# A change to a kernel

A Trainium2 kernel in raw Bass. Each change is traced through the code before it is run; then its result is given, and at the end why.

## The inputs

The reference program's inputs, by name, type and shape:

~~~text
L0_attn_x: float32 [8, 512, 256]
L0_attn_w_down_q: float32 [128, 256]
L0_attn_w_down_kv: float32 [128, 256]
L0_attn_w_up_q: float32 [1024, 128]
L0_attn_w_up_k: float32 [1024, 128]
L0_attn_w_up_v: float32 [1024, 128]
L0_attn_w_out: float32 [256, 1024]
L0_attn_ln_scale: float32 [256]
L0_attn_ln_bias: float32 [256]
L0_ffn_w1: float32 [1024, 256]
L0_ffn_b1: float32 [1024]
L0_ffn_w2: float32 [256, 1024]
L0_ffn_b2: float32 [256]
L1_attn_Wq: float32 [256, 256]
L1_attn_Wk: float32 [256, 256]
L1_attn_Wv: float32 [256, 256]
L1_attn_Wo: float32 [256, 256]
L1_ffn_Wg: float32 [256, 8]
L1_ffn_bg: float32 [8]
L1_ffn_W1: float32 [8, 256, 1024]
L1_ffn_b1: float32 [8, 1024]
L1_ffn_W2: float32 [8, 1024, 256]
L1_ffn_b2: float32 [8, 256]
~~~

## The kernel

This version passes the check below. Parts that the changes do not touch are left out, as marked.

~~~python
from contextlib import ExitStack
import numpy as np
import concourse.bass as bass
from concourse import mybir
F32 = mybir.dt.float32
F32R = mybir.dt.float32r
ALU = mybir.AluOpType
ACT = mybir.ActivationFunctionType
AX = mybir.AxisListType
P = 128
B, S, D = 8, 512, 256
T = B * S
NT = S // P
KC = D // P
H0, DH = 16, 64
NP = H0 // 2
FF = 1024
MC = FF // P
H1, DE = 16, 16
NE = 8
TT = T // P
TILE = 256
TB = TILE // P
# ... lines 24 to 30 stand in the diff
PE, DVE, ACTE, POOL = range(WORKERS)
class Stage:
    def __init__(self, nc, ctx, name):
        self.nc, self.ctx, self.name = nc, ctx, name
# ... lines 35 to 37 left out
    def sb(self, name, shape, dt=F32):
        return self.ctx.enter_context(self.nc.sbuf_tensor(f"{self.name}_{name}", shape, dt))
    def bank(self, name, shape=(P, 512)):
        return self.ctx.enter_context(self.nc.psum_tensor(f"{self.name}_{name}", list(shape), F32))
    def lasting(self, name):
        return self.ctx.enter_context(self.nc.semaphore(f"{self.name}_{name}"))
    def sem(self, name):
        s = self.lasting(name)
        self.cleared.append(s)
        return s
    def meet(self, eng, worker):
        eng.sem_inc(self.arrived, 1)
        eng.wait_ge(self.go[worker], 1)
        eng.sem_clear(self.go[worker])
    def lead(self, eng, workers=WORKERS):
        eng.wait_ge(self.arrived, workers)
        for s in self.cleared:
            eng.sem_clear(s)
        eng.sem_clear(self.arrived)
        for go in self.go[:workers]:
            eng.sem_inc(go, 1)
def product(nc, out, l_hi, l_lo, r_hi, r_lo, start, stop, **kw):
    nc.tensor.matmul(out, l_lo, r_hi, start=start, stop=False, **kw)
    nc.tensor.matmul(out, l_hi, r_lo, start=False, stop=False, **kw)
    return nc.tensor.matmul(out, l_hi, r_hi, start=False, stop=stop, **kw)
def layer_norm(nc, dve, x, out, stats, mean_var, var_eps, std, rstd, shift, ready, done, root_done):
    sem, n = done
# ... lines 65 to 71 left out
    nc.vector.tensor_scalar(var_eps, mean_var[:, :, 1], EPS, None, ALU.add).then_inc(sem, 1)
# ... lines 73 to 78 left out
    for t in range(tiles):
        nc.vector.tensor_scalar(out[:, t, :], x[:, t, :], rstd[:, t:t + 1], shift[:, t:t + 1],
                                ALU.mult, ALU.add).then_inc(sem, 1)
# ... lines 82 to 88 left out
def stage_f(nc, x, w1_rows, w1_t, w2_t, b1, b2, wd_t, ln_sb, ident_d, part, latents):
    with ExitStack() as ctx:
        st = Stage(nc, ctx, "f")
        sb, bank, sem = st.sb, st.bank, st.sem
        ident = sb("ident", [P, P])
        ones = sb("ones", [P, P])
        b1_c = sb("b1_c", [P, MC])
        b2_row = sb("b2_row", [P, D])
# ... lines 97 to 112 left out
        xT_hi = sb("xT_hi", [P, KC, S], F32R)
# ... lines 114 to 127 left out
        pU = [bank(f"pU{i}") for i in range(3)]
        pY = [bank(f"pY{i}", (P, 2, D)) for i in range(2)]
        loaded = st.lasting("loaded")
        ident_in = st.lasting("ident_in")
# ... lines 132 to 156 left out
        y_done = sem("y_done")
# ... lines 158 to 160 left out
        with nc.Block() as block:
            @block.sync
            def _(sp):
                def one(sp, b, more):
                    sp.wait_ge(stored, 16)
                    sp.sem_clear(stored)
                    sp.sem_inc(out_free, 1)
# ... lines 168 to 173 left out
                    sp.dma_start(tokens(part, b), out[:]).then_inc(stored, 16)
# ... lines 175 to 177 left out
                sp.dma_start(ident[:], ident_d).then_inc(ident_in, 16)
# ... lines 179 to 181 left out
                sp.dma_start(b1_c[:], b1).then_inc(loaded, 16)
                sp.dma_start(b2_row[:], b2).then_inc(loaded, 16)
# ... lines 184 to 186 left out
                sp.sem_inc(stored, 16)
# ... lines 188 to 194 left out
            def _(pool):
# ... lines 196 to 199 left out
                nc.gpsimd.tensor_tensor(wd_lo[:], wd[:], wd_hi[:], ALU.subtract).then_inc(wd_split, 1)
                st.meet(pool, POOL)
                with pool.Fori(0, B) as b:
                    nc.gpsimd.tensor_tensor(base[:], x_t[:], xn[:], ALU.add).then_inc(base_done, 1)
                    for c in range(KC):
# ... lines 205 to 207 left out
                        nc.gpsimd.tensor_tensor(hT_lo[:, c, :], hT[:, c, :], hT_hi[:, c, :],
                                                ALU.subtract).then_inc(hT_split, 1)
                    pool.wait_ge(base_done, 1)
                    for t in range(NT):
                        nc.gpsimd.tensor_tensor(base[:, t, :], base[:, t, :], b2_row[:],
                                                ALU.add).then_inc(base_done, 1)
# ... lines 214 to 316 left out
            def _(pe):
# ... lines 318 to 323 left out
                def one(more):
# ... lines 325 to 335 left out
                    for i in range(2):
                        for c in range(KC):
                            cols = slice((2 * c + i) * P, (2 * c + i + 1) * P)
# ... lines 339 to 375 left out
GROUP = 4
def stage_a(nc, wq_t, wk_t, wv_t, wo_t, rope_c, rope_s, neg_blocks_d, ident_d, part, latents, inverses, x1):
    with ExitStack() as ctx:
        st = Stage(nc, ctx, "a")
        sb, sem = st.sb, st.lasting
        ident = sb("ident", [P, P])
        neg_blocks = sb("neg_blocks", [P, NT, P])
        ones = sb("ones", [P, P], F32R)
        row_of = sb("row_of", [P, GROUP, DH])
# ... lines 385 to 388 left out
        w_hi = {n: sb(f"w{n}_hi", [P, f], F32R) for n, (_, f) in names.items()}
        w_lo = {n: sb(f"w{n}_lo", [P, f], F32R) for n, (_, f) in names.items()}
# ... lines 391 to 393 left out
        w_split = sem("w_split")
# ... lines 395 to 418 left out
        with ExitStack() as ctx2:
            raw = {n: ctx2.enter_context(nc.sbuf_tensor(f"a_raw_{n}", [P, f], F32)) for n, (_, f) in names.items()}
# ... lines 421 to 453 left out
        RQ = 2
# ... lines 455 to 469 left out
        def number(*what):
            rounds[what] = len(rounds)
# ... lines 472 to 509 left out
        with nc.Block() as block:
# ... lines 511 to 561 left out
            def _(pe):
# ... lines 563 to 567 left out
                def queries_and_keys(u):
# ... lines 569 to 571 left out
                    cols = slice(P * p, P * p + P)
# ... lines 573 to 576 left out
                def values(b, half, i):
                    pair, done = begin("values", b, half, i)
                    pe.wait_ge(latents_in, 16 * (b + 1))
                    cols = slice(half * 512, half * 512 + 512)
                    for j in range(2):
                        ts = slice((2 * i + j) * P, (2 * i + j + 1) * P)
# ... lines 583 to 585 left out
                def scores(u, t):
                    pair, done = begin("max", u, t)
                    pe.wait_ge(qk_hi_done, u + 1)
                    for h in range(2):
                        rows = slice(64 * h, 64 * h + 64)
# ... lines 591 to 598 left out
                def shifted(u, t):
# ... lines 600 to 605 left out
                    hi, lo = qk_hi[:, u % RQ, :, :], qk_lo[:, u % RQ, :, :]
                    for i, (k, q) in enumerate(((lo, hi), (hi, lo), (hi, hi))):
                        for h in range(2):
                            rows = slice(64 * h, 64 * h + 64)
# ... lines 610 to 612 left out
                    for h in range(2):
                        rows = slice(64 * h, 64 * h + 64)
# ... lines 615 to 637 left out
                def project_out(b, t):
                    pair, done = begin("out", b, t)
                    pe.wait_ge(norm_done, NP // 2 * (b + 1))
                    ts = slice(t * P, (t + 1) * P)
# ... lines 642 to 678 left out
            def _(dve):
# ... lines 680 to 697 left out
                def invert(g, half):
                    cols = slice(half * S // 2, (half + 1) * S // 2)
# ... lines 700 to 702 left out
                    nc.vector.reciprocal(inv[:, cols], pD[:, cols]).then_inc(inv_done, 1)
# ... lines 704 to 710 left out
                def add_out(b, t):
                    pair, read = wait_filled(dve, "out", b, t)
                    dve.wait_ge(part_in, 16 * (b + 1))
                    nc.vector.tensor_tensor(x_t[:, t, :], pair[:, 0, 0:D], x_t[:, t, :], ALU.add).then_inc(read, 1)
# ... lines 715 to 743 left out
            def _(act):
                def qk_high(u):
# ... lines 746 to 748 left out
                    nc.scalar.copy(qk_hi[:, u % RQ, :, :], by_cos[:, u % 2, :, :]).then_inc(qk_hi_done, 1)
                def values(b, half, i):
# ... lines 751 to 758 left out
                    act.sem_inc(read, 1)
                def take_values(u):
# ... lines 761 to 763 left out
                    nc.scalar.copy(att[:, u % RA, :], pA[:]).then_inc(att_out, 1)
# ... lines 765 to 784 left out
            def _(pool):
                def rope(u):
                    pool.wait_ge(swapped_in, 64 * (u + 1))
                    wait_read(pool, "qk", u)
                    nc.gpsimd.tensor_tensor(by_cos[:, u % 2, :, :], by_cos[:, u % 2, :, :], swapped[:],
                                            ALU.add).then_inc(rope_done, 1)
                def qk_low(u):
# ... lines 792 to 794 left out
                    nc.gpsimd.tensor_tensor(qk_lo[:, u % RQ, :, :], by_cos[:, u % 2, :, :], qk_hi[:, u % RQ, :, :],
                                            ALU.subtract).then_inc(qk_lo_done, 1)
                def add_up(u, t):
# ... lines 798 to 804 left out
                    nc.gpsimd.tensor_tensor(total[:, u % 2, :, :], before, pr[:, n % RP, :, :],
                                            ALU.add).then_inc(summed, 1)
# ... lines 807 to 819 left out
NC1 = KC
VG = D + NE
CL = 32
def stage_b(nc, wq_t, wk_t, wvg_t, wo_t, bg, own2_d, causal_d, blocks_d, before_d, ident_d,
            lower_d, ids_d, starts_d, thresholds_d, weights, x1, out, dens, invs, rows, dispatch):
# ... lines 825 to 831 stand in the diff
        before = sb("before", [P, NE, NE])
        bg_row = sb("bg_row", [P, NE])
        wo = sb("wo", [P, 4, D])
        names = {"q": (wq_t, KC * D), "k": (wk_t, KC * D), "v": (wvg_t, KC * VG)}
        w_hi = {n: sb(f"w{n}_hi", [P, f], F32R) for n, (_, f) in names.items()}
        w_lo = {n: sb(f"w{n}_lo", [P, f], F32R) for n, (_, f) in names.items()}
        raw = {n: sb(f"raw_{n}", [P, f]) for n, (_, f) in names.items()}
# ... lines 839 to 843 left out
        small = sb("small", [P, 4, NT])
        xT_hi = sb("xT_hi", [P, KC, S], F32R)
        xT_lo = sb("xT_lo", [P, KC, S], F32R)
# ... lines 847 to 856 stand in the diff
        den = sb("den", [P, 64])
        inv_rows = sb("inv_rows", [P, 4, S])
        lg = sb("lg", [P, NT, NE])
# ... lines 860 to 864 left out
        rank = sb("rank", [P, NT, NE])
# ... lines 866 to 874 left out
        slots = sb("slots", [P, 2, NT], mybir.dt.int32)
        pad = sb("pad", [P, TB, DW])
        thresholds = sb("thresholds", [P, NE, MAX_TRIPS - 1])
# ... lines 878 to 884 stand in the diff
        pS = st.bank("pS", (P, NC1, 8, CL))
        loaded = sem("loaded")
        w_split = sem("w_split")
# ... lines 888 to 904 left out
        o_done = sem("o_done")
# ... lines 906 to 913 left out
        gate_exp = sem("gate_exp")
        prior_step = sem("prior_step")
        slot_step = sem("slot_step")
# ... lines 917 to 922 stand in the diff
        def number(*what):
            rounds[what] = len(rounds)
        def number_slot(b, t):
            for c in range(NC1):
                if t < 3:
                    number("xqk"[t], b, c)
            if t == 3:
                for i in range(NT):
                    number("v", b, i)
                for c in range(NC1):
                    number("k_nat", b, c)
        for t in range(NT):
# ... lines 935 to 944 stand in the diff
        def wait_filled(eng, *what):
            n = rounds[what]
            eng.wait_ge(round_done[n % 2], n // 2 + 1)
            return pG[n % 2], round_read[n % 2]
        def wait_read(eng, *what):
            n = rounds[what]
            eng.wait_ge(round_read[n % 2], n // 2 + 1)
        with nc.Block() as block:
            @block.sync
            def _(sp):
# ... lines 955 to 958 left out
                def invert(b):
# ... lines 960 to 965 left out
                    sp.wait_ge(inv_out, 16 * (b + 1))
                    if b >= 1:
                        sp.wait_ge(norm_done, NT * b)
# ... lines 969 to 974 stand in the diff
                load(0)
                for n, (src, _) in names.items():
                    sp.dma_start(raw[n][:], src).then_inc(loaded, 16)
                for dst, src in ((ident, ident_d), (own2, own2_d), (causal, causal_d), (blocks, blocks_d),
                                 (before, before_d), (bg_row, bg), (wo, wo_t), (lower, lower_d), (ids, ids_d),
# ... lines 980 to 1000 stand in the diff
            def _(pe):
                def begin(*what):
                    n = rounds[what]
# ... lines 1004 to 1012 left out
                def project(w, b, out_c):
                    bank, done = begin(w, b, out_c)
                    wait_read(pe, "x", b, NC1 - 1)
                    for c in range(KC):
                        cols = slice(c * D + out_c * P, c * D + (out_c + 1) * P)
# ... lines 1018 to 1020 left out
                def values(b, t):
                    bank, done = begin("v", b, t)
                    ts = slice(t * P, (t + 1) * P)
                    for c in range(KC):
                        cols = slice(c * VG, (c + 1) * VG)
# ... lines 1026 to 1034 left out
                def scores(b, t):
                    n = NT * b + t
                    ts = slice(t * P, (t + 1) * P)
                    for c in range(NC1):
                        if t == 0:
                            wait_read(pe, "k", b, c)
                            pe.wait_ge(q_own_done, 2 * (NC1 * b + c + 1))
                        if n >= 1:
                            pe.wait_ge(masked, n)
                        for i in range(4):
                            rows = slice(32 * i, 32 * i + 32)
# ... lines 1046 to 1073 left out
                def weigh(b, t):
# ... lines 1075 to 1086 left out
                    last.then_inc(o_done, 1)
# ... lines 1088 to 1094 left out
                def rank(b):
                    bank, done = begin("rank", b)
                    pe.wait_ge(prior_step, (NT + 1) * (b + 1))
                    nc.tensor.matmul(bank[:, 0:NT * NE], lower[:], sel[:], start=True, stop=False)
                    nc.tensor.matmul(bank[:, 0:NT * NE], ones[:], prior[:, 0:NT, :], start=False, stop=True)
                    nc.tensor.matmul(bank[:, NT * NE:(NT + 1) * NE], ones[:], prior[:, NT, :], start=True,
                                     stop=True).then_inc(done, 1)
# ... lines 1102 to 1116 left out
                for b in range(B + 1):
                    for t in range(NT):
                        if b < B:
                            scores(b, t)
                            if t >= 1:
# ... lines 1122 to 1131 stand in the diff
                            for i in (2 * t - 4, 2 * t - 3):
                                project_out(b - 1, i)
            @block.vector
            def _(dve):
                def norm(b):
                    dve.wait_ge(x_in[b % RX], 16 * (b // RX + 1))
                    if b >= 2:
                        dve.wait_ge(sent[b % 2], 32 * NT * (b // 2))
                        wait_read(dve, "x", b - 2, NC1 - 1)
                    layer_norm(nc, dve, x_t[:, b % RX, :, :], xm[:, b % 2, :, 0:D], stats, mean_var, small[:, 0, :],
                               small[:, 1, :], small[:, 2, :], small[:, 3, :], None, (ln_step, LN_ALL * b), (root, b + 1))
                def x_low(b, c):
                    bank, read = wait_filled(dve, "x", b, c)
                    dve.wait_ge(xT_hi_done, NC1 * b + c + 1)
                    nc.vector.tensor_tensor(xT_lo[:, c, :], bank[:], xT_hi[:, c, :], ALU.subtract).then_inc(read, 1)
                def feature(w, b, c):
                    bank, read = wait_filled(dve, w, b, c)
                    dve.wait_ge(ex_done, 2 * NC1 * b + NC1 * (w == "k") + c + 1)
                    if b >= 2:
                        dve.wait_ge(o_done, NT * (b - 1))
                    nc.vector.scalar_tensor_tensor(out=(qT if w == "q" else kT)[:, b % 2, c, :], in0=bank[:], scalar=0.0,
                                                   in1=ex[:, c, :], op0=ALU.max, op1=ALU.add).then_inc(read, 1)
                def mask(b, t):
                    n = NT * b + t
                    if n >= 2:
                        dve.wait_ge(o_done, n - 1)
# ... lines 1158 to 1161 left out
                def take_state(b, t):
                    n = (NT - 1) * b + t
                    dve.wait_ge(state_done, n + 1)
                    if t == 0 and b >= 1:
                        dve.wait_ge(o_done, NT * (b - 1) + 2)
# ... lines 1167 to 1179 left out
                def normalise(b, t):
                    dve.wait_ge(inv_in, 64 * (b + 1))
                    ts = slice(t * P, (t + 1) * P)
                    nc.vector.tensor_tensor(o[:, b % 2, :, ts], o[:, b % 2, :, ts], inv_rows[:, :, ts],
                                            ALU.mult).then_inc(norm_done, 1)
                def add_out(b, t):
                    bank, read = wait_filled(dve, "out", b, t)
                    nc.vector.tensor_tensor(x_t[:, b % RX, t, :], bank[:, 0:D], x_t[:, b % RX, t, :],
                                            ALU.add).then_inc(read, 1)
                def over(m, shape):
                    return m[:].unsqueeze(2).to_broadcast(shape)
                def choose(b):
# ... lines 1192 to 1216 left out
                    step(9, nc.vector.tensor_tensor(more[:], more[:], same[:], ALU.add))
                    step(10, nc.vector.tensor_reduce(rank[:].rearrange("p t e -> p (t e)"), more[:], AX.X, ALU.add))
                    step(11, nc.vector.tensor_scalar(first[:], rank[:], 0.5, None, ALU.is_lt))
                    step(12, nc.vector.tensor_scalar(sel[:], rank[:], 1.5, None, ALU.is_lt))
                def count_tiles():
                    wait_read(dve, "rank", B - 1)
                    nc.vector.tensor_copy(counts[:], ranks[:, NT, :]).then_inc(counted, 1)
                    nc.vector.tensor_tensor(above[:], ranks[:, NT, :].unsqueeze(2).to_broadcast([P, NE, MAX_TRIPS - 1]),
                                            thresholds[:], ALU.is_gt).then_inc(counted, 1)
                    dve.wait_ge(counted, 2)
# ... lines 1227 to 1232 stand in the diff
                            x_low(b, c)
                        elif t < 3:
                            feature("xqk"[t], b, c)
                    if t == 3:
                        choose(b)
                norm(0)
                for i, n in enumerate(names):
                    dve.wait_ge(w_split, i + 1)
                    nc.vector.tensor_tensor(w_lo[n][:], raw[n][:], w_hi[n][:], ALU.subtract).then_inc(w_lo_done, 1)
# ... lines 1242 to 1244 left out
                for b in range(B + 1):
                    for t in range(NT):
# ... lines 1247 to 1250 left out
                        if b >= 1:
                            if t == 1:
                                invert(b - 1)
                            if t == 2:
                                for i in range(NT):
# ... lines 1256 to 1262 stand in the diff
                                add_out(b - 1, i)
                    if b + 2 < B:
                        norm(b + 2)
            @block.scalar
            def _(act):
# ... lines 1268 to 1270 left out
                def x_high(b, c):
# ... lines 1272 to 1274 left out
                    nc.scalar.copy(xT_hi[:, c, :], bank[:]).then_inc(xT_hi_done, 1)
# ... lines 1276 to 1285 left out
                def values(b, t):
                    bank, read = wait_filled(act, "v", b, t)
                    if b >= 2:
                        act.wait_ge(o_done, NT * (b - 1))
# ... lines 1290 to 1292 left out
                    nc.scalar.copy(v[:, b % 2, t, :, 0:DE], bank[:, 0:D].rearrange("p (h d) -> p h d", d=DE)).then_inc(read, 1)
# ... lines 1294 to 1302 left out
                def take_out(b, t):
                    act.wait_ge(o_done, NT * b + t + 1)
                    if b >= 2 and t == 0:
                        wait_filled(act, "out", b - 2, NT - 1)
                    nc.scalar.copy(o[:, b % 2, :, t * P:(t + 1) * P], pO[:]).then_inc(o_out, 1)
                def take_ranks(b):
                    bank, read = wait_filled(act, "rank", b)
                    if b >= 1:
                        act.wait_ge(slot_step, SLOT * b)
                    nc.scalar.copy(ranks[:], bank[:, 0:(NT + 1) * NE].rearrange("p (t e) -> p t e", e=NE)).then_inc(read, 1)
                def make(b, t):
# ... lines 1314 to 1318 left out
                    if t == 3:
                        for i in range(NT):
                            values(b, i)
                        for c in range(NC1):
# ... lines 1323 to 1326 left out
                for n in names:
                    nc.scalar.copy(w_hi[n][:], raw[n][:]).then_inc(w_split, 1)
                act.wait_ge(fills, 2)
                for t in range(NT):
                    make(0, t)
# ... lines 1332 to 1344 stand in the diff
                    nc.gpsimd.memset(dst[:], value).then_inc(fills, 1)
                nc.gpsimd.memset(xm[:, :, :, D:DW], 0.0).then_inc(fills, 1)
                pool.wait_ge(fills, 5)
                pool.wait_ge(loaded, 16 * (len(names) + 11))
                def own_queries(b):
                    for c in range(NC1):
# ... lines 1351 to 1356 left out
                def add_state(b, t):
                    pool.wait_ge(state_out, (NT - 1) * b + t + 1)
                    if b >= 1:
                        pool.wait_ge(o_done, NT * (b - 1) + t + 2)
                    if t == 2:
                        pool.wait_ge(state_sum, (NT - 2) * b + 1)
                    nc.gpsimd.tensor_tensor(state[:, t, :, :, :], state[:, t - 1, :, :, :], part[:],
                                            ALU.add).then_inc(state_sum, 1)
                def add_chosen(b):
                    pool.wait_ge(gate_step, GATE * (b + 1))
                    if b >= 1:
                        wait_read(pool, "rank", b - 1)
# ... lines 1369 to 1371 left out
                    for t in range(NT):
                        pool.wait_ge(prior_step, (NT + 1) * b + t + 1)
                        nc.gpsimd.tensor_tensor(prior[:, t + 1, :], prior[:, t, :], sel[:, t, :], ALU.add).then_inc(prior_step, 1)
                def find_slots(b):
                    wait_read(pool, "rank", b)
# ... lines 1377 to 1392 left out
                def send(b):
                    for t in range(NT):
                        for i in range(2):
                            pool.indirect_dma_start(out=rows, out_offset=bass.IndirectOffsetOnAxis(ap=slots[:, i, t:t + 1], axis=0),
                                                    in_=xm[:, b % 2, t, :], in_offset=None).then_inc(sent[b % 2], 16)
                nc.gpsimd.tensor_scalar(pad[:, :, D:D + 1], ids[:, 0:TB].unsqueeze(2), float(T), None, ALU.add).then_inc(fills, 1)
                pool.wait_ge(fills, 6)
                own_queries(0)
                for b in range(B):
                    add_chosen(b)
# ... lines 1403 to 1431 stand in the diff
        xT_lo = sb("xT_lo", [P, KC, TILE], F32R)
        h = sb("h", [P, RH, TILE])
        h_hi = sb("h_hi", [P, RH, TILE], F32R)
        h_lo = sb("h_lo", [P, RH, TILE], F32R)
        y = sb("y", [P, TB, D])
        ids_f = sb("ids_f", [P, TB])
        ids = sb("ids", [P, TB], mybir.dt.int32)
# ... lines 1439 to 1449 stand in the diff
        xT_done = sem("xT_done")
        xT_hi_done = sem("xT_hi_done")
        xT_lo_done = sem("xT_lo_done")
        up_done = [sem(f"up_done{i}") for i in range(RH)]
        relu_done = [sem(f"relu_done{i}") for i in range(RH)]
        h_lo_done = [sem(f"h_lo_done{i}") for i in range(RH)]
        down_done = sem("down_done")
        y_done = sem("y_done")
        y_free = sem("y_free")
        y_sent = sem("y_sent")
        ids_in = sem("ids_in")
        ids_done = sem("ids_done")
        def tiles_of(eng, e):
# ... lines 1463 to 1468 stand in the diff
        with nc.Block() as block:
            @block.sync
            def _(sp):
# ... lines 1472 to 1486 stand in the diff
            @block.tensor
            def _(pe):
                def transposes():
                    seen(pe, x_in, 16)
                    for c in range(KC):
                        for t in range(TB):
                            last = nc.tensor.transpose(pX[c][:, t * P:(t + 1) * P], x_t[:, t, c * P:(c + 1) * P], ident[:])
# ... lines 1494 to 1519 stand in the diff
                            up(w, m)
                            if m >= LAG:
                                down(w, m - LAG)
                            if m == MC - 3:
                                transposes()
                        for m in range(MC - LAG, MC):
                            down(w, m)
            @block.scalar
            def _(act):
                def x_high():
                    for c in range(KC):
                        act.wait_ge(xT_done, c + 1)
# ... lines 1532 to 1549 stand in the diff
                def x_low():
                    for c in range(KC):
                        dve.wait_ge(xT_hi_done, c + 1)
                        if c == KC - 1:
# ... lines 1554 to 1567 stand in the diff
                            nc.vector.tensor_tensor(h_lo[:, m % RH, :], h[:, m % RH, :], h_hi[:, m % RH, :],
                                                    ALU.subtract).then_inc(h_lo_done[m % RH], 1)
                        x_low()
                        seen(dve, y_free, 1)
                        for t in range(TB):
# ... lines 1573 to 1595 stand in the diff
                    for t in range(TB):
                        if t == TB - 1:
# ... lines 1598 to 1613 stand in the diff
    c, s = np.cos(freqs), np.sin(freqs)
    return (np.ascontiguousarray(np.concatenate([c, c, c, c])).astype(np.float32),
            np.ascontiguousarray(np.concatenate([s, -s, s, -s])).astype(np.float32))
def neg_blocks():
    m = np.zeros((P, NT, P), np.float32)
# ... lines 1619 to 1629 left out
def lay_out(a):
    even, odd = np.arange(0, DH, 2), np.arange(1, DH, 2)
    rows = (DH * np.arange(H0)[:, None] + np.concatenate([even, odd])[None]).ravel()
# ... lines 1633 to 1635 left out
    return {
# ... lines 1637 to 1652 left out
        "l1_wq": by_chunk(a["L1_attn_Wq"].T),
        "l1_wk": by_chunk(a["L1_attn_Wk"].T),
        "l1_wvg": by_chunk(np.concatenate([a["L1_attn_Wv"].T, a["L1_ffn_Wg"]], 1)),
        "l1_wo": by_group(a["L1_attn_Wo"].T),
        "bg": np.broadcast_to(a["L1_ffn_bg"], (P, NE)),
        "own2_d": np.repeat(np.tile(np.eye(2, dtype=np.float32), (4, 1)), DE, axis=0),
        "causal_d": np.triu(np.ones((P, P), np.float32)),
# ... lines 1660 to 1668 stand in the diff
        "lower_d": np.triu(np.ones((P, P), np.float32), 1),
        "before_d": np.broadcast_to(np.tril(np.ones((NE, NE)), -1).astype(np.float32), (P, NE, NE)),
# ... lines 1671 to 1678 stand in the diff
    def of(names):
        return [aps[n] for n in names.split()]
    stage_f(nc, *of("x w1_rows w1_t w2_t b1 b2 wd_t ln_sb ident_d part latents"))
    stage_a(nc, *of("wq_t wk_t wv_t wo_t rope_c rope_s neg_blocks ident_d part latents inverses x1"))
    with ExitStack() as ctx:
# ... lines 1684 to 1690 stand in the diff
    arrays = {n: np.ascontiguousarray(v) for n, v in lay_out({k: np.asarray(v) for k, v in inputs.items()}).items()}
    nc = bacc.Bacc("TRN2", target_bir_lowering=False, num_devices=1)
    aps = {n: nc.dram_tensor(f"in_{n}", a.shape, F32, kind="ExternalInput").ap() for n, a in arrays.items()}
    for n, shape in SCRATCH.items():
        aps[n] = nc.dram_tensor(f"mid_{n}", shape, F32, kind="Internal").ap()
    aps["out"] = nc.dram_tensor("out_x", (T + TILE, D), F32, kind="ExternalOutput").ap()
    program(nc, aps)
    result = run_bass_kernel_spmd(nc, [{f"in_{n}": a for n, a in arrays.items()}], core_ids=[0])
    return result.results[0]["out_x"][:T].reshape(B, S, D)
~~~

## The check

Each version is built for the chip and then run in the instruction-level simulator with its race detector on. The run must end, and the outputs must be finite and agree with the reference within bounds. A version can fail by a data race, a semaphore race, a deadlock, NaN or inf, wrong values, a read of memory that it has not written, or a refusal by the build. The simulator fills memory that was never written with NaN and refuses most reads of bytes that still belong to an earlier tile.

## Change 1, to the kernel above

~~~diff
--- before.py
+++ after.py
@@ -24,7 +24,9 @@
 MAX_TRIPS = T // TILE
 CAP = T + TILE
 DW = D + 16
-WIDE = 2 * KC * FF + MC + D
+WIDE = 2 * KC * FF
+CHUNKS = 4
+CHUNK = WIDE // CHUNKS
 EPS = 1e-5
 SCALE = 1.0 / 8.0
 WORKERS = 4
@@ -825,7 +827,7 @@
     with ExitStack() as ctx:
         st = Stage(nc, ctx, "b")
         sb, sem = st.sb, st.lasting
-        ident = sb("ident", [P, P])
+        ident = dispatch.ident
         own2 = sb("own2", [P, 2])
         causal = sb("causal", [P, P])
         blocks = sb("blocks", [P, 8, CL])
@@ -847,10 +849,10 @@
         ex = sb("ex", [P, NC1, S])
         qT = sb("qT", [P, 2, NC1, S])
         kT = sb("kT", [P, 2, NC1, S])
-        q_own = sb("q_own", [P, 2, NC1, 2, S])
+        q_own = dispatch.own
         k_nat = sb("k_nat", [P, 2, NT - 1, D])
         v = sb("v", [P, 2, NT, H1, CL])
-        a = sb("a", [P, 2, 4, NC1, 2, P])
+        a = dispatch.scores
         state = sb("state", [P, NT - 1, NC1, 8, CL])
         part = sb("part", [P, NC1, 8, CL])
         o = sb("o", [P, 2, 4, S])
@@ -878,7 +880,7 @@
         above = sb("above", [P, NE, MAX_TRIPS - 1])
         n_trips = sb("n_trips", [P, NE])
         counts = sb("counts", [P, NE], mybir.dt.int32)
-        trips = dispatch.trips
+        trips, rest = dispatch.trips, dispatch.rest
         pG = [st.bank(f"pG{i}") for i in range(2)]
         pA = st.bank("pA", (P, 4, S))
         pO = st.bank("pO", (P, 4, P))
@@ -917,6 +919,9 @@
         sent = [sem(f"sent{i}") for i in range(2)]
         counted = sem("counted")
         padded = sem("padded")
+        dispatched = sem("dispatched")
+        first_hi = sem("first_hi")
+        first_lo = sem("first_lo")
         stored = [sem(f"stored{i}") for i in range(RX)]
         GATE, SLOT = 12, 9
         rounds = {}
@@ -935,10 +940,10 @@
             number_slot(0, t)
         for b in range(B + 1):
             for t in range(NT):
+                if b < B and t == 2:
+                    number("rank", b)
                 if b + 1 < B:
                     number_slot(b + 1, t)
-                if b < B and t == 1:
-                    number("rank", b)
                 if b >= 1 and t >= 2:
                     for i in (2 * t - 4, 2 * t - 3):
                         number("out", b - 1, i)
@@ -969,6 +974,13 @@
                     for j in range(4):
                         sp.dma_start(inv_rows[32 * j:32 * j + 16, :, :].rearrange("p g q -> p (g q)"),
                                      invs[b % 2, j:j + 1, :].to_broadcast([16, 4 * S])).then_inc(inv_in, 16)
+                def end_experts():
+                    sp.wait_ge(counted, 5)
+                    sp.dma_start(out[T:T + TILE, :].rearrange("(t p) d -> p t d", p=P), pad[:, :, 0:D]).then_inc(padded, 16)
+                    for e in range(NE):
+                        count = sp.value_load(counts[0:1, e:e + 1], min_val=0, max_val=T)
+                        sp.dma_start(rows[bass.ds(count + e * CAP, TILE), :].rearrange("(t p) d -> p t d", p=P),
+                                     pad[:]).then_inc(padded, 16)
                 def store(b):
                     wait_read(sp, "out", b, NT - 1)
                     sp.dma_start(tokens(out, b), x_t[:, b % RX, :, :]).then_inc(stored[b % RX], 16)
@@ -980,21 +992,17 @@
                                  (starts, starts_d), (thresholds, thresholds_d)):
                     sp.dma_start(dst[:], src).then_inc(loaded, 16)
                 load(1)
-                sp.dma_start(dispatch.raw[:], weights[0:P, :]).then_inc(padded, 16)
+                sp.dma_start(dispatch.raw[:], weights[0:P, :]).then_inc(dispatched, 16)
                 for b in range(B + 1):
                     if b + 2 < B:
                         load(b + 2)
                     if b >= 1:
                         invert(b - 1)
+                        if b == B:
+                            end_experts()
                         store(b - 1)
-                    if b == B - 1:
-                        sp.wait_ge(counted, 4)
-                        sp.dma_start(out[T:T + TILE, :].rearrange("(t p) d -> p t d", p=P), pad[:, :, 0:D]).then_inc(padded, 16)
-                        for e in range(NE):
-                            count = sp.value_load(counts[0:1, e:e + 1], min_val=0, max_val=T)
-                            sp.dma_start(rows[bass.ds(count + e * CAP, TILE), :].rearrange("(t p) d -> p t d", p=P),
-                                         pad[:]).then_inc(padded, 16)
-                sp.wait_ge(padded, 16 * (NE + 2))
+                sp.wait_ge(dispatched, 16)
+                sp.wait_ge(padded, 16 * (NE + 1))
                 for i in range(RX):
                     sp.wait_ge(stored[i], 16 * B // RX)
             @block.tensor
@@ -1122,10 +1130,10 @@
                                 from_state(b, t)
                             if t < NT - 1:
                                 update_state(b, t)
+                        if b < B and t == 2:
+                            rank(b)
                         if b + 1 < B:
                             make(b + 1, t)
-                        if b < B and t == 1:
-                            rank(b)
                         if b < B:
                             weigh(b, t)
                         if b >= 1 and t >= 2:
@@ -1227,6 +1235,7 @@
                     nc.vector.tensor_reduce(n_trips[:], above[:], AX.X, ALU.add).then_inc(counted, 1)
                     dve.wait_ge(counted, 3)
                     nc.vector.tensor_scalar(trips[:], n_trips[:], 1.0, None, ALU.add).then_inc(counted, 1)
+                    nc.vector.tensor_scalar(rest[:], n_trips[:], 1.0, float(CHUNKS - 1), ALU.add, ALU.min).then_inc(counted, 1)
                 def make(b, t):
                     for c in range(NC1):
                         if t == 0:
@@ -1256,7 +1265,7 @@
                                     normalise(b - 1, i)
                         if b + 1 < B:
                             make(b + 1, t)
-                        if b == B - 1 and t == 2:
+                        if b == B - 1 and t == 3:
                             count_tiles()
                         if b >= 1 and t >= 2:
                             for i in (2 * t - 4, 2 * t - 3):
@@ -1332,13 +1341,18 @@
                 norm_root(1)
                 for b in range(B):
                     for t in range(NT):
+                        if t == 2:
+                            take_ranks(b)
                         if b + 1 < B:
                             make(b + 1, t)
-                        if t == 1:
-                            take_ranks(b)
                         take_out(b, t)
                     if b + 2 < B:
                         norm_root(b + 2)
+                act.wait_ge(o_done, NT * B)
+                act.wait_ge(dispatched, 16)
+                for i in range(CHUNKS):
+                    part_ = slice(i * CHUNK, (i + 1) * CHUNK)
+                    nc.scalar.copy(dispatch.w_hi[:, part_], dispatch.raw[:, part_]).then_inc(first_hi, 1)
             @block.gpsimd
             def _(pool):
                 for dst, value in ((v, 1.0), (inv_rows, 0.0), (ones, 1.0), (pad, 0.0)):
@@ -1403,29 +1417,28 @@
                     add_state(b, 1)
                     if b + 1 < B:
                         own_queries(b + 1)
+                    add_state(b, 2)
                     find_slots(b)
-                    add_state(b, 2)
                     send(b)
+                for i in range(CHUNKS):
+                    part_ = slice(i * CHUNK, (i + 1) * CHUNK)
+                    pool.wait_ge(first_hi, i + 1)
+                    nc.gpsimd.tensor_tensor(dispatch.w_lo[:, part_], dispatch.raw[:, part_], dispatch.w_hi[:, part_],
+                                            ALU.subtract).then_inc(first_lo, 1)
+                pool.wait_ge(first_lo, CHUNKS)
                 for i in range(2):
                     pool.wait_ge(sent[i], 32 * NT * (B // 2))
-def stage_c(nc, weights, ident_d, rows, out, dispatch):
+def stage_c(nc, weights, b1, b2, rows, out, dispatch):
     with ExitStack() as ctx:
         st = Stage(nc, ctx, "c")
         sb, sem = st.sb, st.lasting
-        trips = dispatch.trips
-        raw = [dispatch.raw, sb("raw", [P, WIDE])]
-        ident = sb("ident", [P, P])
-        w1_hi = [sb(f"w1_hi{i}", [P, KC, FF], F32R) for i in range(2)]
-        w1_lo = [sb(f"w1_lo{i}", [P, KC, FF], F32R) for i in range(2)]
-        w2_hi = [sb(f"w2_hi{i}", [P, MC, D], F32R) for i in range(2)]
-        w2_lo = [sb(f"w2_lo{i}", [P, MC, D], F32R) for i in range(2)]
-        b1_c = [sb(f"b1_c{i}", [P, MC]) for i in range(2)]
-        b2_row = [sb(f"b2_row{i}", [P, D]) for i in range(2)]
-        parts = ((0, KC * FF), (KC * FF, 2 * KC * FF), (2 * KC * FF, 2 * KC * FF + MC), (2 * KC * FF + MC, WIDE))
-        raw1 = [r[:, slice(*parts[0])].rearrange("p (c f) -> p c f", f=FF) for r in raw]
-        raw2 = [r[:, slice(*parts[1])].rearrange("p (m d) -> p m d", d=D) for r in raw]
-        raw_b1 = [r[:, slice(*parts[2])] for r in raw]
-        raw_b2 = [r[:, slice(*parts[3])] for r in raw]
+        ident, trips, rest = dispatch.ident, dispatch.trips, dispatch.rest
+        RW = 3
+        w_hi = [dispatch.w_hi] + [sb(f"w_hi{i}", [P, WIDE], F32R) for i in range(1, RW)]
+        w_lo = [dispatch.w_lo] + [sb(f"w_lo{i}", [P, WIDE], F32R) for i in range(1, RW)]
+        raw = [dispatch.raw] + [sb(f"raw{i}", [P, WIDE]) for i in range(1, RW)]
+        b1_c = sb("b1_c", [P, NE, MC])
+        b2_row = sb("b2_row", [P, NE, D])
         RH, LAG = 4, 3
         x_t = sb("x_t", [P, TB, DW])
         xT_hi = sb("xT_hi", [P, KC, TILE], F32R)
@@ -1439,11 +1452,10 @@
         pX = [st.bank(f"pX{c}", (P, TILE)) for c in range(KC)]
         pU = [st.bank(f"pU{i}", (P, TILE)) for i in range(RH)]
         pY = [st.bank(f"pY{t}", (P, D)) for t in range(TB)]
-        ident_in = sem("ident_in")
-        first_hi = sem("first_hi")
-        first_lo = sem("first_lo")
-        raw_in = [sem(f"raw_in{i}") for i in range(2)]
-        w_split = sem("w_split")
+        b1_in = sem("b1_in")
+        b2_in = sem("b2_in")
+        raw_in = [sem(f"raw_in{i}") for i in range(RW)]
+        w_step = sem("w_step")
         splits = sem("splits")
         x_in = sem("x_in")
         x_free = sem("x_free")
@@ -1463,6 +1475,8 @@
             return eng.value_load(trips[0:1, e:e + 1], min_val=1, max_val=MAX_TRIPS)
         def row_of(e, i):
             return nc.s_assert_le(i, MAX_TRIPS - 1) * TILE + e * CAP
+        def load_weights(eng, e):
+            eng.dma_start(raw[e % RW][:], weights[e * P:(e + 1) * P, :]).then_inc(raw_in[e % RW], 16)
         def seen(eng, s, n):
             eng.wait_ge(s, n)
             eng.sem_clear(s)
@@ -1472,15 +1486,13 @@
                 def load(at):
                     seen(sp, x_free, 1)
                     sp.dma_start(x_t[:], rows[bass.ds(at, TILE), :].rearrange("(t p) d -> p t d", p=P)).then_inc(x_in, 16)
-                def load_weights(e):
-                    if e >= 2:
-                        sp.wait_ge(splits, e - 1)
-                    sp.dma_start(raw[e % 2][:], weights[e * P:(e + 1) * P, :]).then_inc(raw_in[e % 2], 16)
-                sp.dma_start(ident[:], ident_d).then_inc(ident_in, 16)
+                sp.dma_start(b1_c[:], b1).then_inc(b1_in, 16)
                 sp.sem_inc(x_free, 1)
                 for e in range(NE):
-                    if e + 1 < NE:
-                        load_weights(e + 1)
+                    if e >= 1 and e + 2 < NE:
+                        if e >= 2:
+                            sp.wait_ge(splits, e - 1)
+                        load_weights(sp, e + 2)
                     with sp.Fori(0, tiles_of(sp, e)) as i:
                         load(row_of(e, i))
                 load(0)
@@ -1494,26 +1506,24 @@
                         last.then_inc(xT_done, 1)
                 def up(w, m):
                     for c in range(KC):
-                        cols = slice(m * P, (m + 1) * P)
-                        last = product(nc, pU[m % RH][:], w1_hi[w][:, c, cols], w1_lo[w][:, c, cols], xT_hi[:, c, :],
+                        last = product(nc, pU[m % RH][:], w_hi[w][:, c * FF + m * P:c * FF + (m + 1) * P],
+                                       w_lo[w][:, c * FF + m * P:c * FF + (m + 1) * P], xT_hi[:, c, :],
                                        xT_lo[:, c, :], c == 0, c == KC - 1)
                     last.then_inc(up_done[m % RH], 1)
                 def down(w, m):
                     seen(pe, h_lo_done[m % RH], 1)
+                    cols = slice(KC * FF + m * D, KC * FF + (m + 1) * D)
                     for t in range(TB):
                         ts = slice(t * P, (t + 1) * P)
-                        last = product(nc, pY[t][:], h_hi[:, m % RH, ts], h_lo[:, m % RH, ts], w2_hi[w][:, m, :],
-                                       w2_lo[w][:, m, :], m == 0, m == MC - 1)
+                        last = product(nc, pY[t][:], h_hi[:, m % RH, ts], h_lo[:, m % RH, ts], w_hi[w][:, cols],
+                                       w_lo[w][:, cols], m == 0, m == MC - 1)
                         if m == MC - 1:
                             last.then_inc(down_done, 1)
-                pe.wait_ge(ident_in, 16)
                 transposes()
                 for e in range(NE):
-                    w = e % 2
+                    w = e % RW
                     if e:
                         pe.wait_ge(splits, e)
-                    else:
-                        pe.wait_ge(first_lo, 2)
                     with pe.Fori(0, tiles_of(pe, e)):
                         seen(pe, xT_lo_done, KC)
                         for m in range(MC):
@@ -1532,18 +1542,18 @@
                         nc.scalar.copy(xT_hi[:, c, :], pX[c][:]).then_inc(xT_hi_done, 1)
                     act.sem_clear(xT_done)
                     act.sem_inc(x_free, 1)
-                nc.scalar.copy(w1_hi[0][:], raw1[0]).then_inc(first_hi, 1)
                 x_high()
-                for dst, src in ((w2_hi[0], raw2[0]), (b1_c[0], raw_b1[0]), (b2_row[0], raw_b2[0])):
-                    nc.scalar.copy(dst[:], src).then_inc(first_hi, 1)
+                load_weights(nc.scalar, 1)
+                act.dma_start(b2_row[:], b2).then_inc(b2_in, 16)
+                load_weights(nc.scalar, 2)
+                act.wait_ge(b1_in, 16)
                 for e in range(NE):
-                    w = e % 2
                     with act.Fori(0, tiles_of(act, e)):
                         for m in range(MC):
                             seen(act, up_done[m % RH], 1)
                             for dst in (h, h_hi):
                                 nc.scalar.activation(dst[:, m % RH, :], pU[m % RH][:], ACT.Relu,
-                                                     bias=b1_c[w][:, m:m + 1]).then_inc(relu_done[m % RH], 1)
+                                                     bias=b1_c[:, e, m:m + 1]).then_inc(relu_done[m % RH], 1)
                         x_high()
             @block.vector
             def _(dve):
@@ -1554,14 +1564,10 @@
                             dve.sem_clear(xT_hi_done)
                         nc.vector.tensor_tensor(xT_lo[:, c, :], pX[c][:], xT_hi[:, c, :],
                                                 ALU.subtract).then_inc(xT_lo_done, 1)
-                dve.wait_ge(first_hi, 1)
-                nc.vector.tensor_tensor(w1_lo[0][:], raw1[0], w1_hi[0][:], ALU.subtract).then_inc(first_lo, 1)
                 x_low()
-                dve.wait_ge(first_hi, 4)
-                nc.vector.tensor_tensor(w2_lo[0][:], raw2[0], w2_hi[0][:], ALU.subtract).then_inc(first_lo, 1)
                 dve.sem_inc(y_free, 1)
+                dve.wait_ge(b2_in, 16)
                 for e in range(NE):
-                    w = e % 2
                     with dve.Fori(0, tiles_of(dve, e)):
                         for m in range(MC):
                             seen(dve, relu_done[m % RH], 2)
@@ -1573,23 +1579,24 @@
                             dve.wait_ge(down_done, t + 1)
                             if t == TB - 1:
                                 dve.sem_clear(down_done)
-                            nc.vector.tensor_tensor(y[:, t, :], pY[t][:], b2_row[w][:], ALU.add).then_inc(y_done, 1)
+                            nc.vector.tensor_tensor(y[:, t, :], pY[t][:], b2_row[:, e, :], ALU.add).then_inc(y_done, 1)
             @block.gpsimd
             def _(pool):
-                def split(e):
-                    w = e % 2
-                    pool.wait_ge(raw_in[w], 16 * ((e + 1) // 2))
-                    for dst, src in ((b1_c, raw_b1), (b2_row, raw_b2), (w1_hi, raw1), (w2_hi, raw2)):
-                        nc.gpsimd.tensor_copy(dst[w][:], src[w]).then_inc(w_split, 1)
-                    pool.wait_ge(w_split, 4)
-                    for dst, src, hi in ((w1_lo, raw1, w1_hi), (w2_lo, raw2, w2_hi)):
-                        nc.gpsimd.tensor_tensor(dst[w][:], src[w], hi[w][:], ALU.subtract).then_inc(w_split, 1)
-                    seen(pool, w_split, 6)
-                    pool.sem_inc(splits, 1)
-                def send(at):
+                def split(e, at):
+                    w, part = e % RW, bass.ds(at, CHUNK)
+                    nc.gpsimd.tensor_copy(w_hi[w][:, part], raw[w][:, part]).then_inc(w_step, 1)
+                    seen(pool, w_step, 1)
+                    nc.gpsimd.tensor_tensor(w_lo[w][:, part], raw[w][:, part], w_hi[w][:, part],
+                                            ALU.subtract).then_inc(w_step, 1)
+                    seen(pool, w_step, 1)
+                def load_ids(at):
                     pool.dma_start(ids_f[:], rows[bass.ds(at, TILE), D:D + 1].rearrange("(t p) o -> p (t o)", p=P),
                                    allow_slow_non_contiguous=True).then_inc(ids_in, 16)
-                    pool.wait_ge(ids_in, 16)
+                def settle(s, n):
+                    pool.wait_ge(s, n)
+                    pool.dma_reset(range(s.num, s.num + 1))
+                    pool.sem_clear(s)
+                def send():
                     pool.wait_ge(y_done, 1)
                     nc.gpsimd.tensor_copy(ids[:], ids_f[:]).then_inc(ids_done, 1)
                     seen(pool, ids_done, 1)
@@ -1598,16 +1605,30 @@
                             seen(pool, y_done, TB)
                         pool.indirect_dma_start(out=out, out_offset=bass.IndirectOffsetOnAxis(ap=ids[:, t:t + 1], axis=0),
                                                 in_=y[:, t, :], in_offset=None, compute_op=ALU.add).then_inc(y_sent, 16)
-                    pool.wait_ge(y_sent, 16 * TB)
-                    for s in (ids_in, y_sent):
-                        pool.dma_reset(range(s.num, s.num + 1))
-                        pool.sem_clear(s)
-                    pool.sem_inc(y_free, 1)
                 for e in range(NE):
-                    if e + 1 < NE:
-                        split(e + 1)
+                    ahead = e + 2 < NE
+                    load_ids(e * CAP)
+                    if e == 0:
+                        pool.wait_ge(raw_in[1], 16)
+                        for c in range(CHUNKS):
+                            split(1, c * CHUNK)
+                        pool.sem_inc(splits, 1)
+                    if ahead:
+                        pool.wait_ge(raw_in[(e + 2) % RW], 16 * (1 + (e + 2) // RW - ((e + 2) % RW == 0)))
+                    settle(ids_in, 16)
                     with pool.Fori(0, tiles_of(pool, e)) as i:
-                        send(row_of(e, i))
+                        send()
+                        load_ids(row_of(e, i) + TILE)
+                        if ahead:
+                            split(e + 2, (i % CHUNKS) * CHUNK)
+                        pool.wait_ge(y_sent, 16 * TB)
+                        settle(ids_in, 16)
+                        settle(y_sent, 16 * TB)
+                        pool.sem_inc(y_free, 1)
+                    if ahead:
+                        with pool.Fori(pool.value_load(rest[0:1, e:e + 1], min_val=1, max_val=CHUNKS - 1), CHUNKS) as i:
+                            split(e + 2, i * CHUNK)
+                        pool.sem_inc(splits, 1)
 def rope_tables():
     inv_freq = 1.0 / 10000.0 ** (np.arange(0, DH, 2, dtype=np.float32) / DH)
     freqs = np.outer(np.arange(S, dtype=np.float32), inv_freq)[:, (2 * np.arange(32)) % 32].T
@@ -1660,9 +1681,9 @@
         "blocks_d": np.repeat(np.repeat(np.eye(8, dtype=np.float32), DE, axis=0)[:, :, None], CL, axis=2),
         "weights": np.concatenate([
             a["L1_ffn_W1"].reshape(NE, KC, P, FF).transpose(0, 2, 1, 3).reshape(NE, P, -1),
-            a["L1_ffn_W2"].reshape(NE, MC, P, D).transpose(0, 2, 1, 3).reshape(NE, P, -1),
-            a["L1_ffn_b1"].reshape(NE, MC, P).transpose(0, 2, 1),
-            np.broadcast_to(a["L1_ffn_b2"][:, None, :], (NE, P, D))], 2).reshape(NE * P, WIDE),
+            a["L1_ffn_W2"].reshape(NE, MC, P, D).transpose(0, 2, 1, 3).reshape(NE, P, -1)], 2).reshape(NE * P, WIDE),
+        "e_b1": a["L1_ffn_b1"].reshape(NE, MC, P).transpose(2, 0, 1),
+        "e_b2": np.broadcast_to(a["L1_ffn_b2"], (P, NE, D)),
         "ids": np.arange(T, dtype=np.float32).reshape(TT, P).T,
         "starts": np.broadcast_to(CAP * np.arange(NE, dtype=np.float32), (P, NT, NE)),
         "thresholds": np.broadcast_to(TILE * np.arange(1, MAX_TRIPS, dtype=np.float32), (P, NE, MAX_TRIPS - 1)),
@@ -1671,8 +1692,17 @@
     }
 class Dispatch:
     def __init__(self, nc, ctx):
-        self.trips = ctx.enter_context(nc.sbuf_tensor("d_trips", [P, NE], mybir.dt.int32))
-        self.raw = ctx.enter_context(nc.sbuf_tensor("d_raw", [P, WIDE], F32))
+        def sb(name, shape, dt=F32):
+            return ctx.enter_context(nc.sbuf_tensor(f"d_{name}", shape, dt))
+        self.ident = sb("ident", [P, P])
+        self.trips = sb("trips", [P, NE], mybir.dt.int32)
+        self.rest = sb("rest", [P, NE], mybir.dt.int32)
+        self.raw = sb("raw", [P, WIDE])
+        with ExitStack() as early:
+            self.scores = early.enter_context(nc.sbuf_tensor("d_scores", [P, 2, 4, NC1, 2, P], F32))
+            self.own = early.enter_context(nc.sbuf_tensor("d_own", [P, 2, NC1, 2, S], F32))
+        self.w_hi = sb("w_hi", [P, WIDE], F32R)
+        self.w_lo = sb("w_lo", [P, WIDE], F32R)
 SCRATCH = {"part": (T, D), "x1": (T + S, D), "latents": ((B + 1) * P, 4 * S), "inverses": (2, 2, GROUP, S),
            "dens": (2, 4, 4 * S), "invs": (2, 4, 4 * S), "rows": (NE * CAP, DW)}
 def program(nc, aps):
@@ -1684,7 +1714,7 @@
         dispatch = Dispatch(nc, ctx)
         stage_b(nc, *of("l1_wq l1_wk l1_wvg l1_wo bg own2_d causal_d blocks_d before_d ident_d lower_d ids starts "
                         "thresholds weights x1 out dens invs rows"), dispatch)
-        stage_c(nc, *of("weights ident_d rows out"), dispatch)
+        stage_c(nc, *of("weights e_b1 e_b2 rows out"), dispatch)
 def kernel(**inputs):
     import concourse.bacc as bacc
     from concourse.bass_utils import run_bass_kernel_spmd
~~~

### Trace

1. Hunks in order.
- Constants: `WIDE` becomes 4096; `CHUNKS` = 4, `CHUNK` = 1024.
- Stage b buffers: `ident`, `q_own`, `a` come from `dispatch`; `rest` and semaphores `dispatched`, `first_hi`, `first_lo` are new.
- The `rank` round moves from t == 1 after the slot to t == 2 before it, in the numbering, PE and ACT. `count_tiles` moves to t == 3 and gains a fifth increment.
- SP: `end_experts` moves to b == B; `padded` now ends at 16 * 9.
- ACT splits expert 0 into `dispatch.w_hi`, and Pool into `dispatch.w_lo`. `add_state(b, 2)` moves ahead of `find_slots(b)`.
- Stage c: three weight slots (`RW` = 3), all biases resident, Pool split by chunk inside the tile loop, ids prefetched one tile ahead.
- Host arrays: `e_b1`, `e_b2`. `Dispatch` frees `scores` and `own` before it allocates `w_hi` and `w_lo`.

2. Aliasing. `scores` is 2*4*2*2*128 = 4096 floats, 16 KiB; `own` is 2*2*2*512 = 4096 floats, 16 KiB. `w_hi` and `w_lo` are 16 KiB each and are allocated after `early` closes, so they may take these bytes. Can `w_hi` be written while `a` or `q_own` is read? ACT does `act.wait_ge(o_done, NT * B)` = 32 first. `o_done` is incremented by `last.then_inc(o_done, 1)` at the end of each `weigh`, and the skill page on TensorE says that matmuls complete in program order. The scores that read `q_own` precede the last weigh. Both buffers are dead at that point, whichever one a new tile lands on. Pool's write of `w_lo` chunk i follows `first_hi` ≥ i + 1, which follows the same wait. `raw` is covered by `act.wait_ge(dispatched, 16)`. Pool waits `first_lo` = 4 before leaving. This closes.

3. Rank round. Numbering at t == 2: rank(b), then slot (b+1, 2). PE: `rank(b)` then `make(b + 1, t)`. ACT: `take_ranks(b)` then `make`. The orders agree, so bank parity agrees. For b = 7 there is no slot; rank comes before the two `out` rounds of t = 2, the same on PE.
Can it stall? `rank` needs `prior_step` ≥ 5(b+1), from `add_chosen(b)`, which precedes `own_queries(b + 1)` on Pool and depends on `choose(b)` made one batch earlier. ACT's overwrite of `ranks` waits `slot_step` ≥ 9b, from `find_slots(b-1)`, which Pool runs before `add_chosen(b)`. No loop appears.

4. `add_state(b, 2)` first. It waits `state_out` ≥ 3b + 3, fed by `update_state(b, 2)`, which PE issues before `rank(b)`, and by the DVE's `take_state`. It also waits `o_done` ≥ 4(b-1) + 4 = 4b, met by the previous batch. Neither needs `find_slots(b)`. The DVE call order is partly left out, but the printed waits show no dependence on the slots.

5. `counted`. Increments: counts 1, above 2, n_trips 3, trips 4, rest 5. SP waits 5, so all are in. `rest` reads `n_trips` after `counted` ≥ 3. `rest` = min(n + 1, 3), in 1..3. At b == B, SP runs `invert(7)`, then waits 5; the DVE's `count_tiles` ran at (7, 3), so nothing circular. `padded`: one store to `out` plus eight to `rows` = 9, as waited.

6. Weight slots. Loads: ACT takes e = 1 and 2, SP takes 3..7. Pool waits for e+2: slot 2 → 16; 3 → slot 0, 16*(1+1-1) = 16; 4 → slot 1, 32; 5 → slot 2, 32; 6 → slot 0, 16*(1+2-1) = 32; 7 → slot 1, 48. Slot 0 skips expert 0, which counted on `dispatched`; all agree with the loads issued.
May SP overwrite raw too soon? Load 3 overwrites `dispatch.raw`, last read in stage b. Load 4 waits `splits` ≥ 1 (expert 1 split); load 7 waits 4 (experts 1..4). This closes.

7. `w_hi`/`w_lo` reuse. During expert e Pool writes slot (e+2) % 3 = (e-1) % 3. The first split in the loop follows `send()`, whose `pool.wait_ge(y_done, 1)` follows PE's `down` of expert e, so PE has left e-1. PE at e waits `splits` ≥ e. `splits` is 1 after expert 1, and e+2 after Pool's expert e. PE at 2 needs Pool's expert 0 finished, whose tiles PE has already produced; PE's trailing transposes need only x.

8. Chunk coverage. Trips 1: loop chunk 0, remainder 1, 2, 3. Trips 3: loop 0, 1, 2, remainder 3. Trips 5: loop 0, 1, 2, 3, 0, remainder 3 again, rewriting equal values from unchanged raw into a slot nobody reads before `splits` rises. `seen(pool, w_step, 1)` separates copy from subtract, which the skill page on GPSIMD wants only across cores, and orders each clear.

9. Biases. `b1_in` is waited by ACT before its loop, `b2_in` by DVE before its loop. Shapes: (P, NE, MC) and (P, NE, D) match. `ident` was loaded in stage b under the `dispatch` tile. Stage c size: dispatch about 48.6 KiB, four weight tiles 64, two raws 32, `b2_row` 8, the rest about 20: near 173 KiB, far below 208.

10. Ids. `load_ids(e * CAP)` then `settle`; trip i copies `ids_f` to `ids`, sees `ids_done`, then prefetches tile i+1 into `ids_f`. The scatter reads `ids`, not `ids_f`; `ids` is rewritten only after `y_sent` ≥ 32. `settle(ids_in)` comes after the y_sent wait, so `dma_reset` meets no outstanding Pool DMA. `y_free` follows `y_sent`. The right ids reach each tile.

11. Bounds of the prefetch: largest start is 15*256 + 7*4352 + 256 = 34560, plus 256 = 34816 = NE * CAP. In bounds.
But does the last prefetch read written rows? With count = 1000, trips = 4 and the read covers 1024..1279, while the pad wrote 1000..1255. Rows 1256..1279 were never written, so some `ids_f` elements become NaN. They are consumed by nothing: after the last trip `load_ids` of the next expert overwrites `ids_f` whole, and that load is settled before `send()`. For expert 7 nothing follows. So no value depends on them. A simulator that objects to a plain copy of unwritten DRAM would stop here; the memset of `xm[:, :, :, D:DW]` hints at care about that, but the Trainium skill does not say.

12. Build risks: `(i % CHUNKS) * CHUNK` and the `Fori` with a register start. The start is declared 1..3 and the end is 4, so i * 1024 + 1024 ≤ 4096. Operands are SBUF on Pool, legal. Nothing printed refuses them.

13. Weighing: orderings, counts and aliasing close. The riskiest new access that affects values is `w_hi` over `a`, closed by `act.wait_ge(o_done, NT * B)`. The remaining doubt is the discarded prefetch of unwritten rows, which would surface as a read or NaN complaint. The forecast is a pass, with that reservation.

Verdict before the run: it passes the check (chance of passing: 66 in 100).

### Result

The version produced NaN or inf.

~~~text
NonfiniteError: mid_rows has 55 nan elements, 21.484375%
~~~

## Trying a fix

Step 11 found this fault. In `mid_rows has 55 nan elements, 21.484375%`, 55 of 256 ids are NaN: the last prefetch runs 55 rows past the pad. A repair can write those rows; a second pad tile per expert keeps the prefetch, provided `CAP` leaves room.

~~~diff
--- before.py
+++ after.py
@@ -23,5 +23,5 @@
 TB = TILE // P
 MAX_TRIPS = T // TILE
-CAP = T + TILE
+CAP = T + 2 * TILE
 DW = D + 16
 WIDE = 2 * KC * FF
@@ -980,6 +980,7 @@
                     for e in range(NE):
                         count = sp.value_load(counts[0:1, e:e + 1], min_val=0, max_val=T)
-                        sp.dma_start(rows[bass.ds(count + e * CAP, TILE), :].rearrange("(t p) d -> p t d", p=P),
-                                     pad[:]).then_inc(padded, 16)
+                        for ahead in (0, TILE):
+                            sp.dma_start(rows[bass.ds(count + (e * CAP + ahead), TILE), :].rearrange("(t p) d -> p t d", p=P),
+                                         pad[:]).then_inc(padded, 16)
                 def store(b):
                     wait_read(sp, "out", b, NT - 1)
@@ -1003,5 +1004,5 @@
                         store(b - 1)
                 sp.wait_ge(dispatched, 16)
-                sp.wait_ge(padded, 16 * (NE + 1))
+                sp.wait_ge(padded, 16 * (2 * NE + 1))
                 for i in range(RX):
                     sp.wait_ge(stored[i], 16 * B // RX)
~~~

The pad now reaches `count` + 511, and the last prefetch ends at 256 * trips + 255, which never exceeds that, also for count 0. With `CAP` 4608 the largest store ends exactly at `NE * CAP`, and no expert's pad enters the next region. `padded` ends at 16 * 17. The risks are a left-out use of the old `CAP` and a fault in the later expert loops that the early stop hid. A pass is likely. Chance of passing: 78 in 100.

The patched version passed the check.

The pass confirms that the discarded prefetch was the fault that stopped the run, and that the expert loops behind it hold in the simulator; the patched version was not run on a chip. The patch cures the fault by writing what is read, and adds no new order inside the loops. It changes no output value, since nothing uses the ids of that last prefetch: what it removes is the read of unwritten rows that the check refuses. It costs eight more pad stores and 2048 more rows of scratch. Skipping or clamping the last trip's prefetch would be another place to mend.

## Why change 1 failed

The rule that decides comes from the check's own text: memory that was never written is NaN, and a read of it fails the version. The run shows that this covers a DMA whose result nothing uses. Before the change `send(at)` loaded the ids of its own tile only, so the read stayed inside sent or padded rows.

By the code this read would not harm a run on a chip: it stays in bounds, and `ids_f` is overwritten before its next use or not used again.

The trace in hindsight. Step 11 reached the place, and its example and its finding that the values are discarded are right. It left the checker's reaction as a doubt, although the check's text names a read of unwritten memory as a failure.

Step 13 then forecast a pass with that reservation. Yet the read is met for any expert whose count is not a positive multiple of 256, whatever the schedule; a count of 0 meets it too. The pad in `end_experts` is exactly `TILE` rows, which covers the rest of the last tile but in general not a whole window past it. The patched version gives the pad that second window and moves `CAP` with it, so that a full expert's pad still ends inside its own region.

To carry over. When a load is moved one trip ahead, compare the last trip's window with the rows actually written or padded, and under a checker that fills unwritten memory with NaN count the read itself as a fault even if its result is thrown away.
